# A change to a kernel

A Trainium2 kernel in raw Bass. Each change is traced through the code before it is run; then its result is given, and at the end why.

## The inputs

From the reference program:

~~~python
kernel_name = 'mk_gps_d2_gnn_r16_dc8b11'
~~~

The reference program's inputs, by name, type and shape:

~~~text
x: float32 [6250, 256]
src: int32 [106250]
dst: int32 [106250]
edge_attr_4: float32 [106250, 4]
edge_attr_8: float32 [106250, 8]
node_vec1: float32 [6250, 1]
L0_gnn_W: float32 [256, 256]
L0_gnn_att_src: float32 [4, 64]
L0_gnn_att_dst: float32 [4, 64]
L0_gnn_bias: float32 [256]
L0_mix_w_qkv: float32 [256, 768]
L0_mix_b_qkv: float32 [768]
L0_mix_kln_g: float32 [32]
L0_mix_kln_b: float32 [32]
L0_mix_vln_g: float32 [32]
L0_mix_vln_b: float32 [32]
L0_mix_w1: float32 [256, 256]
L0_mix_b1: float32 [256]
L0_mix_w2: float32 [256, 256]
L0_mix_b2: float32 [256]
L0_ffn_Wr: float32 [256, 8]
L0_ffn_br: float32 [8]
L0_ffn_W1: float32 [8, 256, 512]
L0_ffn_b1: float32 [8, 512]
L0_ffn_W2: float32 [8, 512, 256]
L0_ffn_b2: float32 [8, 256]
L0_ffn_gamma: float32 [256]
L0_ffn_beta: float32 [256]
L1_gnn_sc_w0: float32 [64, 64]
L1_gnn_sc_w1: float32 [64, 64]
L1_gnn_lin1_w0: float32 [64, 64]
L1_gnn_lin1_w1: float32 [64, 64]
L1_gnn_fc_w1: float32 [8, 64]
L1_gnn_fc_w2: float32 [64, 256]
L1_gnn_lin2_w00: float32 [64, 64]
L1_gnn_lin2_w01: float32 [64, 64]
L1_gnn_lin2_w10: float32 [64, 64]
L1_gnn_lin2_w11: float32 [64, 64]
L1_mix_Wqkv: float32 [1536, 256]
L1_mix_Wout: float32 [256, 512]
L1_mix_bout: float32 [256]
L1_ffn_attention_mask: float32 [8, 1, 1, 256]
L1_ffn_wr: float32 [256, 1]
L1_ffn_br: float32 [1]
L1_ffn_w1: float32 [256, 1024]
L1_ffn_b1: float32 [1024]
L1_ffn_w2: float32 [1024, 256]
L1_ffn_b2: float32 [256]
~~~

## The kernel

This version passes the check below. Parts that the changes do not touch are left out, as marked.

~~~python
from contextlib import ExitStack, contextmanager
import concourse.bass as bass
from concourse import mybir
F32 = mybir.dt.float32
I32 = mybir.dt.int32
BF16 = mybir.dt.bfloat16
U32 = mybir.dt.uint32
U16 = mybir.dt.uint16
ALU = mybir.AluOpType
ACT = mybir.ActivationFunctionType
AX = mybir.AxisListType
N = 6250
C = 256
R = 125
TILES = N // R
CH = 2 * R
CHUNKS = N // CH
E = 106250
P = 128
GT = 5
# ... lines 21 to 25 left out
SLOTS = 6
AHEAD = 3
W = 64
# ... lines 29 to 54 left out
def hold(eng, sem, value):
    eng.wait_ge(sem, value)
    eng.nop(nofuse=True)
# ... lines 58 to 70 left out
        last = nc.vector.tensor_scalar(xn[:, t, :], x[:, t, :], rn[:, t, 0:1], rn[:, t, 1:2], ALU.mult, ALU.add)
    return last
def front0(env):
    nc, a, sem, ident, ones, stats = (env[k] for k in ("nc", "a", "sem", "ident", "ones", "stats"))
# ... lines 75 to 80 left out
    with ExitStack() as ctx:
        sb = lambda n, s, d=F32: ctx.enter_context(nc.sbuf_tensor("f0_" + n, s, d))
        pb = lambda n, s: ctx.enter_context(nc.psum_tensor("f0_" + n, s, F32))
# ... lines 84 to 134 left out
        s_acc = sem("f0_accumulated")
# ... lines 136 to 178 left out
        with nc.Block() as block:
# ... lines 180 to 209 left out
            def _(v):
# ... lines 211 to 219 left out
                def step(u, s, lo, hi):
# ... lines 221 to 243 left out
                    if lo >= 1:
                        v.wait_ge(s_acc, 2 * u)
                    for t in range(2):
# ... lines 247 to 252 left out
                        nc.vector.tensor_tensor(
                            out=kvn[:, t, 258:514].rearrange("p (h d) -> p h d", d=HD),
                            in0=kvt[:, t, C:2 * C].rearrange("p (h d) -> p h d", d=HD),
                            in1=ri[:, t, 8:16].unsqueeze(2).broadcast_to([R, 8, HD]), op=ALU.mult).then_inc(s_kvn, 1)
# ... lines 257 to 297 left out
            def _(pe):
# ... lines 299 to 325 left out
                def sums(u, s):
                    for t in range(2):
                        i = 2 * u + t
                        pe.wait_ge(s_kvn, i + 1)
                        for g in range(2):
                            nc.tensor.matmul(pS[:, 129 * g:129 * g + 129], kvn[:, t, 258 + 128 * g:386 + 128 * g],
                                             kvn[:, t, 129 * g:129 * g + 129], start=False, stop=False,
                                             skip_group_check=True)
                        for g in range(2):
                            last = nc.tensor.matmul(pK[:, g:g + 1], kvn[:, t, 129 * g:129 * g + 128], ones[0:R, 0:1],
                                                    start=False, stop=False, skip_group_check=True)
                        last.then_inc(s_acc, 1)
# ... lines 338 to 372 left out
        with nc.Block() as block:
# ... lines 374 to 384 left out
            def _(pe):
# ... lines 386 to 413 left out
                nc.tensor.transpose(pT[0:8, 1, 0:R], amax[:, :], ident[0:R, 0:R]).then_inc(s_f["amT"], 1)
                pe.wait_ge(s_f["am1"], 1)
                nc.tensor.transpose(pT[0:1, 1, 128:136], am1[:, :], ident[0:8, 0:8]).then_inc(s_f["amr"], 1)
# ... lines 417 to 510 left out
def edge_indices(env):
    nc, a, sem, ident = (env[k] for k in ("nc", "a", "sem", "ident"))
    srcI, dstRel, baseF, spanI = (env[k] for k in ("srcI", "dstRel", "baseF", "spanI"))
    with ExitStack() as ctx:
        sb = lambda n, s, d=F32: ctx.enter_context(nc.sbuf_tensor("ei_" + n, s, d))
# ... lines 516 to 524 left out
        sp_ = sb("sp", [1, GROUPS])
# ... lines 526 to 530 left out
        with nc.Block() as block:
            @block.sync
            def _(sp):
# ... lines 534 to 545 left out
                sp.dma_start(gB[:, :], gd[0:1, :].broadcast_to([P, GROUPS])).then_inc(s_row, 16)
# ... lines 547 to 588 left out
def edge_passes(env, layer, iotaW, zero, one_pass, dma_sems, sems):
# ... lines 590 to 592 left out
    with nc.Block() as block:
        @block.gpsimd
        def _(pool):
            nc.gpsimd.iota(iotaI[:, :], pattern=[[1, W]], base=0, channel_multiplier=0).then_inc(s_i, 1)
# ... lines 597 to 623 left out
def edges0(env, acc, den):
    nc, sem, ident = (env[k] for k in ("nc", "sem", "ident"))
    srcI, baseI = env["srcI"], env["baseI"]
    with ExitStack() as ctx:
        sb = lambda n, s, d=F32: ctx.enter_context(nc.sbuf_tensor("e0_" + n, s, d))
        pb = lambda n, s: ctx.enter_context(nc.psum_tensor("e0_" + n, s, F32))
# ... lines 630 to 632 left out
        oh = sb("oh", [P, SLOTS, GT, W])
# ... lines 634 to 637 left out
        us = sb("us", [128, 2, TAB0])
        eye2 = sb("eye2", [128, W])
        pT = pb("pT", [W, 1024])
        pE = pb("pE", [P, 2, 512])
        pU = pb("pU", [128, 2, 512])
        pF = pb("pF", [128, 2, 512])
        s_gat = env["s_rows"]
        s_dw = [sem(f"e0_dw{i}") for i in range(SLOTS)]
        s_ix, s_oh, s_T, s_ohT, s_E, s_lg, s_ed, s_p, s_msg, s_acc, s_us, s_flip, s_add = (
            sem("e0_" + n) for n in ("ix", "oh", "T", "ohT", "E", "logits", "exponents", "p", "msg", "acc", "copied",
                                     "flip", "added"))
        with nc.Block() as block:
            @block.vector
            def _(v):
                nc.vector.tensor_tensor(out=eye2[:, :], in0=ident[:, 0:W], in1=ident[:, W:2 * W], op=ALU.add)
                v.drain()
        def one_pass():
            with nc.Block() as block:
# ... lines 656 to 666 left out
                def _(sp):
                    def step(g, s, lo, hi):
# ... lines 669 to 671 left out
                        sp.dma_start(dw[:, s, :], env["dst_tab"][bass.ds(base, W), :]).then_inc(s_dw[s], 16)
                    sweep(sp, GROUPS, step, SLOTS, AHEAD)
                @block.scalar
                def _(act):
                    def stage(g, s, lo):
                        if lo >= SLOTS:
                            hold(act, s_msg, g - SLOTS + 1)
# ... lines 679 to 686 left out
                    def copied(g, s, lo):
                        if lo >= 2:
                            hold(act, s_flip, g - 1)
                        hold(act, s_acc, g + 1)
                        nc.scalar.copy(us[:, s % 2, :], pU[:, s % 2, 0:TAB0]).then_inc(s_us, 1)
                    def step(g, s, lo, hi):
# ... lines 693 to 699 left out
                        if lo >= 3:
                            hold(act, s_acc, g - 2)
# ... lines 702 to 712 left out
                def _(v):
                    def hots(g, s, lo):
                        if lo >= SLOTS:
                            v.wait_ge(s_acc, g - SLOTS + 1)
                        one_hots(nc, env, env["iotaW"][:, :], oh[:, s, :, :], g).then_inc(s_oh, 1)
                    def add(g, s):
                        base = v.value_load(baseI[0:1, bass.ds(g, 1)], min_val=0, max_val=N)
                        v.wait_ge(s_flip, g + 1)
                        w = acc[:, :, bass.ds(base, W)]
                        nc.vector.tensor_tensor(out=w, in0=w,
                                                in1=pF[:, s % 2, 0:2 * W].rearrange("p (k n) -> p k n", k=2), op=ALU.add)
                        w = den[:, bass.ds(base, W)]
                        nc.vector.tensor_tensor(out=w, in0=w, in1=pF[0:H0, s % 2, 2 * W:3 * W], op=ALU.add).then_inc(s_add, 1)
# ... lines 726 to 747 left out
                    def messages(g, s, lo):
                        v.wait_ge(s_p, g + 1)
                        nc.vector.tensor_tensor(
                            out=msg[:, s % 3, :, 0:C].rearrange("p j (h c) -> p j h c", h=H0),
                            in0=rows[:, s, :, 0:C].rearrange("p j (h c) -> p j h c", h=H0),
                            in1=msg[:, s % 3, :, C:TAB0].unsqueeze(3).broadcast_to([P, GT, H0, D0]), op=ALU.mult)\
                          .then_inc(s_msg, 1)
# ... lines 755 to 773 left out
                def _(pe):
                    def turn(g, s, lo):
                        if lo >= 1:
                            pe.wait_ge(s_ohT, g)
                        hold(pe, s_oh, g + 1)
                        for j in range(GT):
                            last = nc.tensor.transpose(pT[:, P * j:P * (j + 1)], oh[:, s, j, :], ident[:, :])
# ... lines 781 to 790 left out
                    def sums(g, s, lo):
                        pe.wait_ge(s_msg, g + 1)
                        if lo >= 2:
                            pe.wait_ge(s_us, g - 1)
                        for j in range(GT):
                            h = W * (j % 2)
                            last = nc.tensor.matmul(pU[h:h + W, s % 2, 0:TAB0], oh[:, s, j, :], msg[:, s % 3, j, :],
                                                    start=j < 2, stop=j >= GT - 2)
                        last.then_inc(s_acc, 1)
                    def flip(g, s, lo):
                        pe.wait_ge(s_us, g + 1)
                        if lo >= 2:
                            pe.wait_ge(s_add, g - 1)
                        for k in range(2):
                            nc.tensor.matmul(pF[:, s % 2, k * W:k * W + W], us[:, s % 2, 128 * k:128 * k + 128],
                                             eye2[:, :], start=True, stop=True)
                        nc.tensor.matmul(pF[0:H0, s % 2, 2 * W:3 * W], us[:, s % 2, C:TAB0], eye2[:, :],
                                         start=True, stop=True).then_inc(s_flip, 1)
                    def step(g, s, lo, hi):
# ... lines 810 to 815 left out
                        if lo >= 2:
                            sums(g - 2, (s - 2) % SLOTS, lo - 2)
# ... lines 818 to 821 left out
                        if lo == GROUPS - 1:
                            sums(g - 1, (s - 1) % SLOTS, lo - 1)
                            flip(g - 2, s, lo)
                            sums(g, s, lo)
# ... lines 826 to 828 left out
        edge_passes(env, 0, env["iotaW"][:, :], [acc[:, :, :], den[:, :]], one_pass, s_gat,
                    s_dw + [s_ix, s_oh, s_T, s_ohT, s_E, s_lg, s_ed, s_p, s_msg, s_acc, s_us, s_flip, s_add])
def row_bc(ap, parts):
    return ap.rearrange("(o n) -> o n", o=1).broadcast_to([parts, ap.shape[0]])
def back0(env, acc, den):
    nc, a, sem, ident, ones, stats = (env[k] for k in ("nc", "a", "sem", "ident", "ones", "stats"))
# ... lines 835 to 837 left out
    with ExitStack() as ctx:
        sb = lambda n, s, d=F32: ctx.enter_context(nc.sbuf_tensor("b0_" + n, s, d))
        pb = lambda n, s: ctx.enter_context(nc.psum_tensor("b0_" + n, s, F32))
        w2 = sb("w2", [128, 2, C])
# ... lines 842 to 845 left out
        us = sb("us", [128, 2, 2, CH])
# ... lines 847 to 859 left out
        pU, pN, pH, pO, pT = (pb("pU", [R, 2, 512]), pb("pN", [R, 512]), pb("pH", [128, 512]), pb("pO", [R, 2, 512]),
                              pb("pT", [128, 512]))
        pSum = pb("pSum", [128, 512])
# ... lines 863 to 866 left out
        s_us, s_U, s_H, s_g, s_O, s_x1, s_var, s_rstd, s_rn, s_xn1, s_T, s_xT, s_dn, s_rd, s_sum, s_sc, s_xx = (
            sem("b0_" + n) for n in ("sums", "U", "H", "gelu", "O", "x1", "var", "rstd", "scales", "xn1", "T", "xT", "den",
                                     "read", "xsum", "xscale", "xx"))
        with nc.Block() as block:
            @block.sync
            def _(sp):
                sp.dma_start(w2[:, :, :], a["L0_mix_w2"].rearrange("(k p) n -> p k n", p=128)).then_inc(s_w, 16)
# ... lines 874 to 888 left out
        with nc.Block() as block:
# ... lines 890 to 916 left out
            def _(act):
                def pick(u, s, lo):
                    if lo >= 2:
                        hold(act, s_U, u - 1)
                    nc.scalar.copy(us[:, s, :, :], acc[:, :, bass.ds(u * CH, CH)])
                    nc.scalar.copy(ds_[:, s, :], den[:, bass.ds(u * CH, CH)]).then_inc(s_us, 1)
# ... lines 923 to 974 left out
            def _(v):
# ... lines 976 to 985 left out
                def step(u, s, lo, hi):
# ... lines 987 to 994 left out
                    nc.vector.tensor_tensor(
                        out=ya[:, :, :].rearrange("p t (h c) -> p t h c", h=H0),
                        in0=ht[:, s, :, 0:C].rearrange("p t (h c) -> p t h c", h=H0),
                        in1=pself[:, bass.ds(u * 2, 2), :].unsqueeze(3).broadcast_to([R, 2, H0, D0]), op=ALU.mult)
                    v.drain()
                    nc.vector.reciprocal(dn[:, :, :], dn[:, :, :])
                    nc.vector.tensor_tensor(out=yb[:, :, :], in0=ya[:, :, :],
                                            in1=pU[:, s, :].rearrange("p (t c) -> p t c", t=2), op=ALU.add)
# ... lines 1003 to 1005 left out
                    nc.vector.tensor_tensor(
                        out=ya[:, :, :].rearrange("p t (h c) -> p t h c", h=H0),
                        in0=yb[:, :, :].rearrange("p t (h c) -> p t h c", h=H0),
                        in1=dn[:, :, :].unsqueeze(3).broadcast_to([R, 2, H0, D0]), op=ALU.mult)
# ... lines 1010 to 1026 left out
            def _(pe):
                def front(u, s, lo):
                    pe.wait_ge(s_us, u + 1)
                    if lo >= 2:
                        pe.wait_ge(s_rd, u - 1)
                    for t in range(2):
                        for k in range(2):
                            nc.tensor.transpose(pU[:, s, t * C + 128 * k:t * C + 128 * k + 128],
                                                us[:, s, k, t * R:t * R + R], ident[:, :])
                    if lo >= 1:
                        hold(pe, s_dn, u)
                    for t in range(2):
                        last = nc.tensor.transpose(pN[:, t * H0:t * H0 + H0], ds_[:, s, t * R:t * R + R],
                                                   ident[0:H0, 0:H0])
# ... lines 1041 to 1049 left out
                def turn(u, s, lo):
# ... lines 1051 to 1053 left out
                    for k in range(2):
                        for t in range(2):
                            last = nc.tensor.transpose(pT[:, k * CH + t * R:k * CH + t * R + R],
                                                       xn1[:, s, t, 128 * k:128 * k + 128], ident[0:R, 0:R])
# ... lines 1058 to 1063 left out
                def step(u, s, lo, hi):
# ... lines 1065 to 1071 left out
                    for t in range(2):
                        for f in range(2):
                            last = nc.tensor.matmul(pO[:, s, t * C:(t + 1) * C], gT[:, f, t * R:t * R + R], w2[:, f, :],
# ... lines 1075 to 1091 left out
def ffn0(env):
    nc, a, sem, ident, ones, stats = (env[k] for k in ("nc", "a", "sem", "ident", "ones", "stats"))
    cv = env["chunk_view"]
    x1_v, x2_v = cv(env["x_d"][0]), cv(env["x_d"][1])
    NF = 2 * F0 // 128
    with ExitStack() as ctx:
        sb = lambda n, s, d=F32: ctx.enter_context(nc.sbuf_tensor("m_" + n, s, d))
        pb = lambda n, s: ctx.enter_context(nc.psum_tensor("m_" + n, s, F32))
        w1 = sb("w1", [128, 2, 2, F0])
        w2 = sb("w2", [128, NF, C])
# ... lines 1102 to 1112 left out
        hT = sb("hT", [128, 2, NF, CH])
# ... lines 1114 to 1122 left out
        pH, pO, pT = pb("pH", [128, NF // 2, 512]), pb("pO", [R, 512]), pb("pT", [128, 512])
# ... lines 1124 to 1129 left out
        with nc.Block() as block:
            @block.sync
            def _(sp):
# ... lines 1133 to 1138 left out
                for j in range(2):
# ... lines 1140 to 1143 left out
                    sp.dma_start(w2[:, j * NF // 2:(j + 1) * NF // 2, :],
# ... lines 1145 to 1147 left out
                    sp.dma_start(b2[:, j, :], a["L0_ffn_b2"][ix].broadcast_to([R, C])).then_inc(s_w, 16)
# ... lines 1149 to 1167 left out
            def _(v):
# ... lines 1169 to 1208 left out
                for j in range(2):
                    w = w2[:, j * NF // 2:(j + 1) * NF // 2, :]
# ... lines 1211 to 1216 left out
        with nc.Block() as block:
# ... lines 1218 to 1241 left out
            def _(act):
# ... lines 1243 to 1247 left out
                def step(u, s, lo, hi):
                    if lo >= 2:
                        hold(act, s_O, u - 1)
                    for f in range(NF):
                        if f % 2 == 0:
                            hold(act, s_H, NF // 2 * u + f // 2 + 1)
                        x = nc.scalar.activation(hT[:, s % 2, f, :], pH[:, f // 2, (f % 2) * CH:(f % 2 + 1) * CH], ACT.Gelu,
# ... lines 1255 to 1272 left out
            def _(v):
                def step(u, q, lo, hi):
# ... lines 1275 to 1282 left out
                    nc.vector.tensor_tensor(out=ya[:, :, :], in0=xnb[:, :, :],
                                            in1=b2[:, 0, :].unsqueeze(1).broadcast_to([R, 2, C]), op=ALU.add)
# ... lines 1285 to 1293 left out
                    nc.vector.tensor_tensor(out=yb[:, :, :], in0=ya[:, :, :],
                                            in1=gam[:, 0, :].unsqueeze(1).broadcast_to([R, 2, C]), op=ALU.mult)
                    nc.vector.tensor_tensor(out=xnb[:, :, :], in0=x1[:, q, :, :],
                                            in1=gam[:, 1, :].unsqueeze(1).broadcast_to([R, 2, C]), op=ALU.add)
# ... lines 1298 to 1311 left out
            def _(pe):
# ... lines 1313 to 1324 left out
                def output(u, s, lo):
                    if lo >= 1:
                        pe.wait_ge(s_Or, u)
                    for t in range(2):
                        for f in range(NF):
                            if t == 0 and f % 2 == 0:
                                pe.wait_ge(s_g, NF // 2 * u + f // 2 + 1)
                            last = nc.tensor.matmul(pO[:, t * C:(t + 1) * C], hT[:, s % 2, f, t * R:t * R + R], w2[:, f, :],
                                                    start=f == 0, stop=f == NF - 1)
                    last.then_inc(s_O, 1)
                def turn(u, s, lo):
# ... lines 1336 to 1338 left out
                    for k in range(2):
                        for t in range(2):
                            last = nc.tensor.transpose(pT[:, k * CH + t * R:k * CH + t * R + R],
                                                       xn2[:, s, t, 128 * k:128 * k + 128], ident[0:R, 0:R])
# ... lines 1343 to 1354 left out
def front1(env):
    nc, a, sem, ident, ones = (env[k] for k in ("nc", "a", "sem", "ident", "ones"))
# ... lines 1357 to 1360 left out
    with ExitStack() as ctx:
        sb = lambda n, s, d=F32: ctx.enter_context(nc.sbuf_tensor("f1_" + n, s, d))
# ... lines 1363 to 1380 left out
        pb = lambda n, s: ctx.enter_context(nc.psum_tensor("f1_" + n, s, F32))
        pA, pKV, pY, pS = pb("pA", [128, 2, 512]), pb("pKV", [128, 4, 512]), pb("pY", [R, 512]), pb("pS", [128, 512])
# ... lines 1383 to 1385 left out
        s_kv, s_sq, s_ss, s_sd, s_kvn, s_acc, s_Y, s_row = (
# ... lines 1387 to 1389 left out
        with nc.Block() as block:
# ... lines 1391 to 1416 left out
            def _(pe):
                pe.wait_ge(s_kvw, 32)
                pe.wait_ge(s_m, 2)
                for n in range(6):
                    if n >= 2:
                        pe.wait_ge(s_tc, n - 1)
                    for i in range(4):
# ... lines 1424 to 1427 left out
                        else:
                            last = nc.tensor.transpose(to, wo[:, i % 2, 128 * (2 * (n - 4) + i // 2):
                                                              128 * (2 * (n - 4) + i // 2) + 128], ident[:, :])
                    last.then_inc(s_t, 1)
            @block.vector
            def _(v):
                v.wait_ge(s_m, 1)
                nc.vector.scalar_tensor_tensor(out=centre[:, :], in0=mask[:, :], scalar=-1.0 / 64, in1=ident[:, :],
# ... lines 1436 to 1444 left out
        with nc.Block() as block:
# ... lines 1446 to 1462 left out
            def _(pe):
                def sums(u, t):
                    i = u * 2 + t
                    pe.wait_ge(s_kvn, 2 * i + 2)
                    for g in range(4):
                        last = nc.tensor.matmul(pS[:, 128 * g:128 * g + 128], kvn[:, t, HID + 128 * g:HID + 128 * g + 128],
                                                kvn[:, t, 128 * g:128 * g + 128], start=False, stop=False,
                                                skip_group_check=True)
                    last.then_inc(s_acc, 1)
                def step(u, s, lo, hi):
                    pe.wait_ge(s_ld[s], (u // 2 + 1) * 16)
                    for t in range(2):
# ... lines 1475 to 1482 left out
                        if t == 0:
# ... lines 1484 to 1490 left out
                            if lo >= 1:
                                sums(u - 1, 0)
                        elif lo >= 1:
                            sums(u - 1, 1)
# ... lines 1495 to 1497 left out
                sums(CHUNKS - 1, 0)
                sums(CHUNKS - 1, 1)
# ... lines 1500 to 1521 left out
            def _(v):
                def normalize(u, h, lo):
# ... lines 1524 to 1527 left out
                    if lo >= 1:
                        v.wait_ge(s_acc, u * 2 + t - 1)
                    nc.vector.tensor_tensor(
                        out=kvn[:, t, HID * b:HID * b + HID].rearrange("p (h d) -> p h d", d=64),
                        in0=pKV[0:R, h, :].rearrange("p (h d) -> p h d", d=64),
                        in1=ri[:, b, :].unsqueeze(2).broadcast_to([R, 8, 64]), op=ALU.mult).then_inc(s_kvn, 1)
# ... lines 1534 to 1571 left out
def vector_rows():
    runs = []
    for c in range(3):
        for k in range(2):
            us = [u for u in range(64) if (64 + 3 * u + c) // 128 == k]
            runs.append((k, (64 + 3 * us[0] + c) % 128, c, us[0], len(us)))
    return runs
def edges1(env, z):
    nc, a, sem, ident = (env[k] for k in ("nc", "a", "sem", "ident"))
    srcI, baseI = env["srcI"], env["baseI"]
    PAIRS = (GT + 1) // 2
    with ExitStack() as ctx:
        sb = lambda n, s, d=F32: ctx.enter_context(nc.sbuf_tensor("e1_" + n, s, d))
        pb = lambda n, s: ctx.enter_context(nc.psum_tensor("e1_" + n, s, F32))
        ix = sb("ix", [P, SLOTS, GT], I32)
        rows = sb("rows", [P, 3, GT, C])
        es = sb("es", [P, SLOTS, GT, 8])
# ... lines 1589 to 1603 stand in the diff
        s_ix, s_T, s_esT, s_F, s_h, s_W, s_msg, s_oh, s_acc, s_us, s_flip, s_add = (
            sem("e1_" + n) for n in ("ix", "T", "esT", "F", "silu", "W", "msg", "oh", "acc", "copied", "flip", "added"))
        SILU_NORM = 1.679
        blk = lambda s, j, i: msg[:, s, j, :, :].rearrange("p b c -> p (b c)")[:, 64 * i:64 * i + 64]
        with nc.Block() as block:
# ... lines 1609 to 1615 stand in the diff
            @block.sync
            def _(sp):
                sp.wait_ge(s_wz, 1)
                for j in range(GT):
                    sp.dma_start(w1[8 * j:8 * j + 8, j // 2, 64 * (j % 2):64 * (j % 2) + 64], a["L1_gnn_fc_w1"])\
# ... lines 1621 to 1634 stand in the diff
        es_t, ea_t = (a[n][FULL * GE:E].rearrange("(p j) f -> p (j f)", j=GT) for n in ("edge_attr_8", "edge_attr_4"))
        def one_pass():
            with nc.Block() as block:
                @block.gpsimd
                def _(pool):
                    def step(g, s, lo, hi):
                        hold(pool, s_ix, g + 1)
                        for j in range(GT):
                            nc.gpsimd.indirect_dma_start(
                                out=rows[:, s % 3, j, :], out_offset=None, in_=env["tab1"],
                                in_offset=bass.IndirectOffsetOnAxis(ap=ix[:, s, j:j + 1], axis=0))\
# ... lines 1646 to 1648 left out
                def _(sp):
                    def step(g, s, lo, hi):
                        if lo >= SLOTS:
                            sp.wait_ge(s_T, g - SLOTS + 1)
                            sp.wait_ge(s_oh, g - SLOTS + 1)
# ... lines 1654 to 1658 left out
                def _(act):
                    def stage(g, s, lo):
                        if lo >= 3:
                            hold(act, s_msg, PAIRS * (g - 2))
                        nc.scalar.copy(ix[:, s, :], srcI[:, bass.ds(g * GT, GT)]).then_inc(s_ix, 1)
                    def front(g, s, lo):
# ... lines 1665 to 1668 left out
                        if lo >= 2:
                            hold(act, s_W, PAIRS * (g - 1))
                        hold(act, s_F, g + 1)
                        nc.scalar.activation(hT[:, s % 2, :, :],
                                             pH[:, 0:128 * PAIRS].rearrange("p (i e) -> p i e", e=128)[:, :, 0:P],
                                             ACT.Silu, scale=8.0 ** -0.5).then_inc(s_h, 1)
                    def copied(g, s, lo):
                        if lo >= 2:
                            hold(act, s_flip, g - 1)
                        hold(act, s_acc, g + 1)
                        nc.scalar.copy(us[:, s % 2, :], pU[:, s % 2, :]).then_inc(s_us, 1)
# ... lines 1680 to 1685 left out
                            stage(g + 2, (s + 2) % SLOTS, lo + 2)
                        if hi <= GROUPS - 2:
                            front(g + 1, (s + 1) % SLOTS, lo + 1)
                        if lo >= 1:
                            copied(g - 1, s + 1, lo - 1)
                        if lo == GROUPS - 1:
                            copied(g, s, lo)
                    sweep(act, GROUPS, step, SLOTS, AHEAD)
                @block.vector
                def _(v):
                    def add(g, s):
# ... lines 1697 to 1723 stand in the diff
                            for j in range(n):
                                last = nc.vector.tensor_tensor(
                                    out=m[:, j, :, 1:4, :], in0=wa[:, j, :, 1:2, :].broadcast_to([P, 2, 3, 64]),
# ... lines 1727 to 1734 stand in the diff
                                add(g - i, s + i)
                            v.drain()
                    sweep(v, GROUPS, step, SLOTS, AHEAD)
                @block.tensor
                def _(pe):
                    def front(g, s, lo):
                        if lo >= 1:
                            pe.wait_ge(s_h, g)
                        hold(pe, s_es[s], (g // SLOTS + 1) * 32)
                        nc.tensor.transpose(pT, es[:, s, :, :].rearrange("p j f -> p (j f)"), ident[:, :])\
                          .then_inc(s_T, 1)
                    def first(g, s):
                        hold(pe, s_esT, g + 1)
                        for i in range(PAIRS):
                            last = nc.tensor.matmul(pH[:, P * i:P * (i + 1)], w1[:, i, :], esT[:, s % 2, :],
                                                    start=True, stop=True)
# ... lines 1751 to 1768 stand in the diff
                                    h = W * (j % 2 if j < GT - 1 else c in (1, 2))
# ... lines 1770 to 1786 stand in the diff
                            front(0, 0, 0)
                            first(0, 0)
                        if hi <= GROUPS - 2:
                            front(g + 1, (s + 1) % SLOTS, lo + 1)
                        second(g, s, lo)
                        if hi <= GROUPS - 2:
# ... lines 1793 to 1800 stand in the diff
                            flip(g, s, lo)
                    sweep(pe, GROUPS, step, SLOTS, AHEAD)
        edge_passes(env, 1, iota, [z[:, :, :]], one_pass, s_gat,
                    s_es + [s_ix, s_T, s_esT, s_F, s_h, s_W, s_msg, s_oh, s_acc, s_us, s_flip, s_add])
def back1_loads(env, sp):
    a, s_w = env["a"], env["s_b1w"]
    sc_w, lin2, w1011 = env["b1_sc"], env["b1_lin2"], env["b1_w1011"]
    for r in range(2):
        for i, n in enumerate(("L1_gnn_lin2_w10", "L1_gnn_lin2_w11")):
            sp.dma_start(w1011[64 * r:64 * r + 64, i, :], a[n]).then_inc(s_w, 16)
    sp.dma_start(sc_w[0:64, 0, 0:64], a["L1_gnn_sc_w0"]).then_inc(s_w, 16)
    sp.dma_start(lin2[0:64, 0, 0:64], a["L1_gnn_lin2_w00"]).then_inc(s_w, 16)
# ... lines 1813 to 1816 left out
def back1(env, z):
    nc, a, sem, ident, stats, attr = (env[k] for k in ("nc", "a", "sem", "ident", "stats", "attr"))
# ... lines 1819 to 1822 left out
    with ExitStack() as ctx:
        sb = lambda n, s, d=F32: ctx.enter_context(nc.sbuf_tensor("b1_" + n, s, d))
        pb = lambda n, s: ctx.enter_context(nc.psum_tensor("b1_" + n, s, F32))
# ... lines 1826 to 1840 left out
        pA, pB = pb("pA", [R, 2, 512]), pb("pB", [R, 2, 512])
# ... lines 1842 to 1847 left out
        with nc.Block() as block:
# ... lines 1849 to 1853 left out
            def _(sp):
                sp.dma_start(bout[:, :], row_bc(a["L1_mix_bout"], R)).then_inc(s_w, 16)
                sp.dma_start(wr[:, :], a["L1_ffn_wr"].rearrange("k o -> o k").broadcast_to([R, C])).then_inc(s_w, 16)
                sp.dma_start(br[:, :], a["L1_ffn_br"].rearrange("(o n) -> o n", o=1).broadcast_to([R, 1])).then_inc(s_w, 16)
# ... lines 1858 to 1870 left out
        with nc.Block() as block:
# ... lines 1872 to 1919 left out
            def _(v):
                def step(u, s, lo, hi):
                    v.wait_ge(s_ld[s], (u // 2 + 1) * 48)
                    nc.vector.tensor_tensor(out=ya[:, :, :], in0=xt[:, s, :, :],
                                            in1=bout[:, :].unsqueeze(1).broadcast_to([R, 2, C]), op=ALU.add)
# ... lines 1925 to 1938 left out
                    nc.vector.tensor_tensor(out=pr[:, :, :], in0=xn[:, s, :, :],
                                            in1=wr[:, :].unsqueeze(1).broadcast_to([R, 2, C]), op=ALU.mult)
# ... lines 1941 to 1969 left out
def ffn1(env):
    nc, a, sem, ident, ones, wsel = (env[k] for k in ("nc", "a", "sem", "ident", "ones", "wsel"))
    NF = F1 // 128
# ... lines 1973 to 1978 left out
    with ExitStack() as ctx:
        sb = lambda n, s, d=F32: ctx.enter_context(nc.sbuf_tensor("o_" + n, s, d))
        pb = lambda n, s: ctx.enter_context(nc.psum_tensor("o_" + n, s, F32))
        w1 = sb("w1", [128, 2, F1])
        w2 = sb("w2", [128, NF, C])
        b1 = sb("b1", [128, NF])
        b2 = sb("b2", [R, C])
        before = sb("before", [R, R])
# ... lines 1987 to 1997 left out
        last_ = sb("last", [R, 1 + TILES])
# ... lines 1999 to 2007 left out
        pI, pF = sb("p_i", [R, 1], I32), sb("p_f", [R, 1])
# ... lines 2009 to 2018 left out
        hT = sb("hT", [128, 2, NF, CH])
        yo = sb("yo", [R, 4, 2, C])
        ot = sb("ot", [R, 2, 2, C])
        pH, pO, pS = pb("pH", [128, NF // 2, 512]), pb("pO", [R, 2, 512]), pb("pS", [R, 512])
        pT = pb("pT", [128, 512])
# ... lines 2024 to 2028 left out
        def select(v):
# ... lines 2030 to 2048 left out
            for n in range(ROUNDS):
# ... lines 2050 to 2053 left out
                tt(out=cmp_[:, :, :], in0=k.unsqueeze(1).broadcast_to([R, LADDER, TILES]),
                   in1=thr[:, :].unsqueeze(2).broadcast_to([R, LADDER, TILES]), op=ALU.is_ge)
# ... lines 2056 to 2102 left out
            for f, i in ((steps, stepI), (col, colI), (tF, tI), (pF, pI)):
# ... lines 2104 to 2110 left out
            tt(out=ge[:, :, :], in0=pos[:, :].unsqueeze(2).broadcast_to([R, TILES, CT + 1]),
               in1=steps[:, :].unsqueeze(1).broadcast_to([R, TILES, CT + 1]), op=ALU.is_ge)
# ... lines 2113 to 2117 left out
            ts(rhs[:, :, 1, :], oneB[:, :, :], pF[:, 0:1], None, ALU.mult)
            for i, by in ((0, tF[:, :]), (2, cpart[:, 0, :]), (3, cpart[:, 1, :]), (4, cpart[:, 2, :])):
                tt(out=rhs[:, :, i, :], in0=oneB[:, :, :], in1=by.unsqueeze(2).broadcast_to([R, TILES, CT]), op=ALU.mult)
            v.drain()
            for b in range(TILES // AT):
                if b >= 2:
                    v.wait_ge(s_B, b - 1)
                tt(out=oneA[:, b % 2, :, :], in0=place[:, b * AT:(b + 1) * AT].unsqueeze(2).broadcast_to([R, AT, R]),
                   in1=col[:, :].unsqueeze(1).broadcast_to([R, AT, R]), op=ALU.is_equal).then_inc(s_A, 1)
# ... lines 2127 to 2149 left out
        with nc.Block() as block:
            @block.sync
            def _(sp):
                sp.dma_start(w1[:, :, :], a["L1_ffn_w1"].rearrange("(k p) f -> p k f", p=128)).then_inc(s_w, 16)
                sp.dma_start(b1[:, :], a["L1_ffn_b1"].rearrange("(f p) -> p f", p=128)).then_inc(s_w, 16)
                sp.dma_start(w2[:, :, :], a["L1_ffn_w2"].rearrange("(f p) n -> p f n", p=128)).then_inc(s_w, 16)
# ... lines 2156 to 2158 left out
            def _(pool):
                nc.gpsimd.iota(rungI[:, :], pattern=[[1, LADDER]], base=1, channel_multiplier=0).then_inc(s_rung, 1)
                nc.gpsimd.iota(stepI[:, :], pattern=[[R, CT + 1]], base=0, channel_multiplier=0)
                nc.gpsimd.iota(colI[:, :], pattern=[[1, R]], base=0, channel_multiplier=0)
                nc.gpsimd.iota(tI[:, :], pattern=[[1, TILES]], base=0, channel_multiplier=0)
                nc.gpsimd.iota(pI[:, :], pattern=[[1, 1]], base=0, channel_multiplier=1)
# ... lines 2165 to 2191 left out
        with nc.Block() as block:
# ... lines 2193 to 2216 left out
            def _(act):
# ... lines 2218 to 2231 left out
                def step(u, s, lo, hi):
                    if lo == 0:
                        inputs(0, 0, 0)
                    for f in range(NF):
# ... lines 2236 to 2238 left out
                        x = nc.scalar.activation(hT[:, s % 2, f, 0:n], pH[:, f // 2, (f % 2) * CH:(f % 2) * CH + n],
# ... lines 2240 to 2250 left out
            def _(pe):
                def turn(u, s, lo):
# ... lines 2253 to 2255 left out
                    for k in range(2):
                        for t in range(tiles(lo)):
                            last = nc.tensor.transpose(pT[:, k * CH + t * R:k * CH + t * R + R],
                                                       xg[:, s, t, 128 * k:128 * k + 128], ident[0:R, 0:R])
# ... lines 2260 to 2272 left out
                def step(u, s, lo, hi):
# ... lines 2274 to 2281 left out
                    for t in range(tiles(lo)):
                        for f in range(NF):
                            if t == 0 and f % 2 == 0:
                                pe.wait_ge(s_g, NF // 2 * u + f // 2 + 1)
                            last = nc.tensor.matmul(pO[:, s % 2, t * C:(t + 1) * C], hT[:, s % 2, f, t * R:t * R + R],
                                                    w2[:, f, :], start=f == 0, stop=f == NF - 1)
# ... lines 2288 to 2292 left out
            def _(v):
# ... lines 2294 to 2298 left out
                def step(u, s, lo, hi):
# ... lines 2300 to 2305 left out
                    nc.vector.tensor_tensor(out=y, in0=y, in1=b2[:, :].unsqueeze(1).broadcast_to([R, n, C]), op=ALU.add)
                    v.drain()
                    nc.vector.tensor_tensor(out=y, in0=y, in1=cw[:, 0, bass.ds(u * 2, n)].unsqueeze(2)
                                            .broadcast_to([R, n, C]), op=ALU.mult)
# ... lines 2310 to 2338 left out
def gps_kernel(nc, a, out):
# ... lines 2340 to 2343 left out
    with nc.allow_non_contiguous_dma(reason="bias columns and rows of a strided weight"), ExitStack() as ctx:
        sb = lambda n, s, d=F32: ctx.enter_context(nc.sbuf_tensor(n, s, d))
        env = dict(
# ... lines 2347 to 2354 left out
            ident=sb("ident", [128, 128]), ones=sb("ones", [128, 128]), zeros=sb("zeros", [1, 512]),
# ... lines 2356 to 2363 left out
            iotaI=sb("iota_i", [P, W], I32), iotaW=sb("iota", [P, W]))
        env["s_rows"] = [ctx.enter_context(nc.semaphore(f"edge_rows{i}")) for i in range(SLOTS)]
        ident, ones, zeros = env["ident"], env["ones"], env["zeros"]
        with phase(env):
            s_zero = env["sem"]("const_zeroed")
            with nc.Block() as block:
                @block.gpsimd
                def _(pool):
                    nc.gpsimd.memset(ident[:, :], 0.0).then_inc(s_zero, 1)
# ... lines 2373 to 2375 left out
                    nc.gpsimd.affine_select(out=ident[:, :], in_=ident[:, :], compare_op=ALU.not_equal, fill=1.0,
# ... lines 2377 to 2420 left out
~~~

## The check

Each version is built for the chip and then run in the instruction-level simulator with its race detector on. The run must end, and the outputs must be finite and agree with the reference within bounds. A version can fail by a data race, a semaphore race, a deadlock, NaN or inf, wrong values, a read of memory that it has not written, or a refusal by the build. The simulator fills memory that was never written with NaN and refuses most reads of bytes that still belong to an earlier tile. The race detector takes semaphore waits and drains, with what follows from them, as order. Queue order serves between TensorE's matmuls and transposes, except in the row-tile case below; on another engine it does not order a compute instruction's write after an earlier compute instruction's read, whatever the distance. It also counts as data races, when nothing orders them, two engines on one PSUM bank and 32-partition quadrant, reads included; two matmuls from different row tiles of one tiling mode into one bank and quadrant; and two Pool instructions in which different Q7 cores both read or both write the same 16 partitions, the cores being counted from each operand's start partition. A wait on an engine's compute instruction covers its earlier compute instructions. Most reads of SBUF or PSUM bytes last written under another tensor's name are refused, padding included.

## Change 1, to the kernel above

~~~diff
--- before.py
+++ after.py
@@ -1589,15 +1589,16 @@
         ea = sb("ea", [P, SLOTS, GT, 4])
         esT = sb("esT", [8 * GT, 2, P])
         w1 = sb("w1", [8 * GT, PAIRS, 128])
-        w2 = sb("w2", [128, 2, C])
+        w2 = sb("w2", [128, C])
         hT = sb("hT", [128, 2, PAIRS, P])
-        oh = sb("oh", [P, 2, GT, 4, W])
+        oh = sb("oh", [P, 3, GT, 4, W])
+        eye2 = sb("eye2", [128, W])
         msg = sb("msg", [P, 2, GT, 8, 64])
         us = sb("us", [128, 2, 512])
         pH = pb("pH", [128, 512])
         pT = pH[0:8 * GT, P * PAIRS:P * (PAIRS + 1)]
-        pW, pU, pF, pI = pb("pW", [P, 3, 512]), pb("pU", [128, 2, 512]), pb("pF", [128, 512]), pb("pI", [P, 512])
-        iota = pI[:, 0:W]
+        pW, pL, pU = pb("pW", [P, 4, 512]), pb("pL", [P, 512]), pb("pU", [128, 2, 512])
+        iota = pL[:, C:C + W]
         s_wt, s_wz = sem("e1_weights"), sem("e1_zeroed")
         s_gat = env["s_rows"]
         s_es = [sem(f"e1_es{i}") for i in range(SLOTS)]
@@ -1609,7 +1610,6 @@
             @block.gpsimd
             def _(pool):
                 nc.gpsimd.memset(w1[:, :, :], 0.0)
-                nc.gpsimd.memset(w2[:, :, :], 0.0)
                 for t in (env["b1_sc"], env["b1_lin2"]):
                     nc.gpsimd.memset(t[:, :, :], 0.0)
                 pool.drain().then_inc(s_wz, 1)
@@ -1621,14 +1621,15 @@
                       .then_inc(s_wt, 16)
                 for r in range(2):
                     for i, b in enumerate((0, 3, 2, 1)):
-                        sp.dma_start(w2[64 * r:64 * r + 64, r, 64 * i:64 * i + 64],
+                        sp.dma_start(w2[64 * r:64 * r + 64, 64 * i:64 * i + 64],
                                      a["L1_gnn_fc_w2"][:, 64 * b:64 * b + 64]).then_inc(s_wt, 16)
                 back1_loads(env, sp)
                 sp.wait_ge(s_wt, 16 * (GT + 8))
         with nc.Block() as block:
             @block.vector
             def _(v):
-                nc.vector.tensor_scalar(w2[:, :, :], w2[:, :, :], SILU_NORM / 8.0, None, ALU.mult)
+                nc.vector.tensor_scalar(w2[:, :], w2[:, :], SILU_NORM / 8.0, None, ALU.mult)
+                nc.vector.tensor_tensor(out=eye2[:, :], in0=ident[:, 0:W], in1=ident[:, W:2 * W], op=ALU.add)
                 v.drain()
         es_v, ea_v = (a[n][0:FULL * GE].rearrange("(g p j) f -> g p (j f)", j=GT, p=P)
                       for n in ("edge_attr_8", "edge_attr_4"))
@@ -1697,27 +1698,32 @@
                         base = v.value_load(baseI[0:1, bass.ds(g, 1)], min_val=0, max_val=N)
                         v.wait_ge(s_flip, g + 1)
                         w = z[:, :, bass.ds(base, W)]
-                        f = pF[:, :].rearrange("p (k h n) -> p k h n", k=4, h=2)
-                        nc.vector.tensor_tensor(out=w, in0=w, in1=f[:, :, 0, :], op=ALU.add)
-                        v.drain()
-                        nc.vector.tensor_tensor(out=w, in0=w, in1=f[:, :, 1, :], op=ALU.add).then_inc(s_add, 1)
+                        nc.vector.tensor_tensor(out=w, in0=w, in1=pU[:, s % 2, 0:4 * W].rearrange("p (k n) -> p k n", k=4),
+                                                op=ALU.add).then_inc(s_add, 1)
                     def step(g, s, lo, hi):
-                        if lo >= 2:
-                            v.wait_ge(s_acc, g - 1)
+                        if lo >= 4:
+                            v.wait_ge(s_add, g - 3)
+                        if lo >= 3:
+                            add(g - 3, s + 1)
                         v.wait_ge(s_es[s], (g // SLOTS + 1) * 32)
+                        if lo >= 3:
+                            v.wait_ge(s_acc, g - 2)
                         for j in range(GT):
                             last = nc.vector.scalar_tensor_tensor(
-                                out=oh[:, s % 2, j, :, :], in0=iota.unsqueeze(1).broadcast_to([P, 4, W]),
+                                out=oh[:, s % 3, j, :, :], in0=iota.unsqueeze(1).broadcast_to([P, 4, W]),
                                 scalar=env["dstRel"][:, bass.ds(g * GT + j, 1)],
                                 in1=ea[:, s, j, :].unsqueeze(2).broadcast_to([P, 4, W]),
                                 op0=ALU.is_equal, op1=ALU.mult)
                         last.then_inc(s_oh, 1)
+                        if lo >= 2:
+                            v.wait_ge(s_acc, g - 1)
                         v.wait_ge(s_gat[s], (g // SLOTS + 1) * 16 * GT)
                         for i in range(PAIRS):
                             n = min(2, GT - 2 * i)
                             js = slice(2 * i, 2 * i + n)
                             v.wait_ge(s_W, g * PAIRS + i + 1)
-                            wa = pW[:, i, 0:256 * n].rearrange("p (j b q c) -> p j b q c", j=n, b=2, q=2)
+                            wp = pW[:, 2 * i:2 * i + 2, 0:C] if n == 2 else pL[:, 0:C].unsqueeze(1)
+                            wa = wp.rearrange("p j (b q c) -> p j b q c", b=2, q=2)
                             m = msg[:, s % 2, js, :, :].rearrange("p j (b q) c -> p j b q c", b=2)
                             x0 = rows[:, s % 3, js, 0:64].unsqueeze(2).broadcast_to([P, n, 2, 64])
                             nc.vector.tensor_tensor(out=m[:, :, :, 0, :], in0=wa[:, :, :, 0, :], in1=x0, op=ALU.mult)
@@ -1727,8 +1733,6 @@
                                     in1=rows[:, s % 3, 2 * i + j, 64:256].rearrange("p (q c) -> p q c", q=3).unsqueeze(1)
                                     .broadcast_to([P, 2, 3, 64]), op=ALU.mult)
                             last.then_inc(s_msg, 1)
-                        if lo >= 3:
-                            add(g - 3, s + 1)
                         if lo == GROUPS - 1:
                             for i in (2, 1, 0):
                                 v.drain()
@@ -1751,18 +1755,24 @@
                         last.then_inc(s_F, 1)
                     def second(g, s, lo):
                         pe.wait_ge(s_h, g + 1)
-                        for j in range(GT):
-                            if lo >= 1 and j % 2 == 0:
-                                pe.wait_ge(s_msg, (g - 1) * PAIRS + j // 2 + 1)
-                            last = nc.tensor.matmul(pW[:, j // 2, 256 * (j % 2):256 * (j % 2) + 256],
-                                                    hT[:, s % 2, j // 2, :], w2[:, j % 2, :], start=True, stop=True)
-                            if j % 2 or j == GT - 1:
-                                last.then_inc(s_W, 1)
+                        for i in range(2):
+                            if lo >= 1:
+                                pe.wait_ge(s_msg, (g - 1) * PAIRS + i + 1)
+                            for r in range(2):
+                                last = nc.tensor.matmul(pW[:, 2 * i + r, 0:C], hT[64 * r:64 * r + 64, s % 2, i, :],
+                                                        w2[64 * r:64 * r + 64, :], start=True, stop=True)
+                            last.then_inc(s_W, 1)
+                    def final(g, s, lo):
+                        if lo >= 1:
+                            pe.wait_ge(s_msg, g * PAIRS)
+                        pe.wait_ge(s_oh, g + 1)
+                        nc.tensor.matmul(pL[:, 0:C], hT[0:64, s % 2, 2, :], w2[0:64, :], start=True, stop=True)\
+                          .then_inc(s_W, 1)
                     def sums(g, s, lo):
                         pe.wait_ge(s_msg, (g + 1) * PAIRS)
                         pe.wait_ge(s_oh, g + 1)
                         if lo >= 2:
-                            hold(pe, s_us, g - 1)
+                            hold(pe, s_add, g - 1)
                         for pair in range(0, GT, 2):
                             for c in range(4):
                                 for j in range(pair, min(pair + 2, GT)):
@@ -1770,17 +1780,15 @@
                                     m = msg[:, s % 2, j, :, :]
                                     u8 = pU[h:h + W, s % 2, :].rearrange("p (b c) -> p b c", b=8)
                                     last = nc.tensor.matmul(
-                                        u8[:, 0:4, :] if c == 0 else u8[:, 3 + c:8:4 - c, :], oh[:, s % 2, j, c, :],
+                                        u8[:, 0:4, :] if c == 0 else u8[:, 3 + c:8:4 - c, :], oh[:, s % 3, j, c, :],
                                         m[:, 0:4, :] if c == 0 else m[:, 4:5 + c:c, :],
                                         start=pair + c == 0, stop=j == GT - 1 and c >= 2, skip_group_check=True)
                         last.then_inc(s_acc, 1)
                     def flip(g, s, lo):
                         pe.wait_ge(s_us, g + 1)
-                        if lo >= 1:
-                            pe.wait_ge(s_add, g)
                         for k in range(4):
-                            last = nc.tensor.transpose(pF[:, 128 * k:128 * k + 128],
-                                                       us[:, s % 2, 128 * k:128 * k + 128], ident[:, :])
+                            last = nc.tensor.matmul(pU[:, s % 2, W * k:W * k + W], us[:, s % 2, 128 * k:128 * k + 128],
+                                                    eye2[:, :], start=True, stop=True)
                         last.then_inc(s_flip, 1)
                     def step(g, s, lo, hi):
                         if lo == 0:
@@ -1793,8 +1801,9 @@
                             first(g + 1, s + 1)
                         if lo >= 2:
                             flip(g - 2, s, lo - 2)
+                        final(g, s, lo)
                         if lo >= 1:
-                            sums(g - 1, s + 1, lo - 1)
+                            sums(g - 1, s + 2, lo - 1)
                         if lo == GROUPS - 1:
                             flip(g - 1, s + 1, lo)
                             sums(g, s, lo)
~~~

### Trace

1. Hunks, in order.
- Allocation: `w2` becomes [128, C]; `oh` gets 3 slots; new `eye2`; PSUM is `pH` (1 bank), `pW` (4), `pL` (1), `pU` (2); `pF`, `pI` go; `iota = pL[:, C:C + W]`.
- Pool: the `w2` memset goes.
- SP: `w2` loads fill 64 x 64 blocks without the `r` axis.
- Vector setup: scale of `w2`; `eye2` from `ident`.
- Vector `add`/`step`: one add out of `pU`; `add(g - 3)` moves first; new waits on `s_add`, `s_acc`; `oh` slot `s % 3`; `wa` from `pW` or `pL`.
- The old `add(g - 3)` call goes.
- PE `second`: 64-row matmuls; new `final` into `pL`; `sums` holds on `s_add`.
- `sums` reads `oh[:, s % 3]`; `flip` is a matmul into `pU`, its `s_add` wait goes.
- PE `step`: `final` added; `sums(g - 1, s + 2, ...)`.

2. Space and writers. PSUM: 1 + 4 + 1 + 2 = 8 banks, the limit. `w2`: r = 0, 1 and i = 0..3 cover 128 x 256; 5 + 8 DMAs match `16 * (GT + 8)`. The removed memset carried no wait; the drain still raises `s_wz`. `eye2` is written and drained before `one_pass`. `oh` grows by 5 x 4 x 64 x 4 = 5120 bytes; the SBUF total cannot be formed. The copy of `iota` into `pL[:, 256:320]` lies in `edge_passes`, left out.

3. Slot arithmetic. With `SLOTS = 6`, `(s + 2) % 3 == (s - 1) % 3`, but is `s % 2` kept? `(s + 2) % 2 == s % 2`, which is the parity of g, not of g - 1. Before, `sums(g - 1, s + 1)` gave parity (g - 1) % 2. Inside `sums`, `msg[:, s % 2, j]` and `pU[h:h + W, s % 2]` still use `s % 2`. At g = 1, s = 1 the call is `sums(0, 3, 0)`: `oh[:, 0]` is right, `msg[:, 1]` and `pU[:, 1]` are not. Vector wrote group 0 to `msg[:, 0]`.

4. Follow step 3 on the first trips. PE step 1 issues `second(1)`, `final(1)` (raising `s_W` to 4, 5, 6), then `sums(0, 3, 0)` with `pe.wait_ge(s_msg, 3)` and `pe.wait_ge(s_oh, 1)`. It reads `msg[:, 1]`. The first writer of `msg[:, 1]` is Vector step 1, pair i after `v.wait_ge(s_W, 3 + i + 1)`, raising `s_msg` to 4, 5, 6. PE has waited only for `s_msg >= 3` at this point (`second(1)` waits 1 and 2, `final(1)` waits 3). `v.wait_ge(s_acc, g - 1)` applies only for `lo >= 2`. So the PE read of `msg[:, 1]` and the Vector writes of it are ordered in neither direction, on any schedule. Whether it shows as a race or as a read of unwritten bytes depends on timing: `sums` starts with j = 0, 1, c = 0, reading blocks 0:4 of `msg[:, 1, 0]`.

5. Timing of that first read. PE reaches `final(1)` only after `s_msg >= 3` and `pe.wait_ge(s_oh, 2)`. Vector raises `s_oh` to 2 at the end of its five one-hot instructions of step 1, then passes `s_gat[1]` and `s_W >= 4` (already raised by `second(1)`) and starts writing `msg[:, 1, 0:2]` with three instructions: 256, 384 and 384 elements a partition out of PSUM. PE issues one matmul, `final(1)`, then at once the read of `msg[:, 1, 0, 0:4]`. Blocks 1:4 come from the second Vector instruction, so the PE read probably meets some bytes before they are written and some (block 0) while or after the first instruction writes them. `msg` is a new tensor `e1_msg` with no printed earlier writer: those bytes are unwritten or last written under another name. Both a refused read and a race are open; j = 4 is certainly not ready, since its writer waits for `final(1)` and two earlier pairs.

6. Earlier faults, PE step 0? `second(0)`: row tiles 0:64 and 64:128 write `pW[:, 2i]` and `pW[:, 2i + 1]`, different banks. Across groups each bank keeps its r, so no bank sees two row tiles. `final` uses rows 0:64 into `pL` alone. The Trainium skill, "PSUM — Partial Sum Buffer", states that different row tiles may not share a bank at once; here none do. `lhsT` and `rhs` both start at partition 64r, output [128, 256]: legal. `last.then_inc(s_W, 1)` sits on r = 1, and a wait covers the earlier r = 0 matmul.

7. Bank `pL`, shared by `iota` reads and `final` writes. `final(g)` waits `s_oh >= g + 1` (one-hots of g done) and `s_msg >= 3g` (reads of `pL[:, 0:C]` by g - 1 done). One-hots of g + 1 follow Vector's `wait_ge(s_W, 3g + 3)`. Closed by those three waits. `start=True` clears bits, not data, so `iota` survives.

8. `pW` reuse: `second(g)` pair i waits `s_msg >= 3(g - 1) + i + 1`, the reader of those two banks. `hT` reuse: `hold(act, s_W, PAIRS * (g - 1))` counts `final(g - 2)` as increment 3(g - 1); the count of three per group stands.

9. Deadlock on the early trips? Vector step 0 needs `s_W` 1..3, given by `second(0)`, `final(0)` after `s_oh >= 1`. Vector step 3 `add(0)` needs `s_flip >= 1`, from PE step 2, which needs `s_us >= 1`, from `copied(0)` after `s_acc >= 1`. PE step 3 `sums(2)` holds `s_add >= 1`, and `final(3)` needs `s_oh >= 4`, which follows `add(0)`. No cycle forms among the printed waits.

10. Later consequences of step 3. `sums(0)` writes `pU[:, 1]` while `copied(0)` reads `pU[:, 0]`, which no printed line has written in this phase. In PE step 2, `flip(0)` writes `pU[:, 0]`, then `sums(1, 4, 1)` writes the same bank with no hold (`lo >= 2` is false) while `add(0)` reads it: a bank conflict. All come after step 4. In the last trip `sums(g, s, lo)` has the right slots.

11. `flip` values: `us^T @ eye2` adds partition halves p and p + 64, the sum the two old adds formed; output [128, 64] per k. The single PSUM input of `add` is legal.

12. Weighing. No build refusal appears in the printed lines. The first certain fault is `sums(0, 3, 0)` reading `msg[:, 1]` with only `s_msg >= 3`. Vector's first write of that slot is issued on the same trigger, `s_oh` reaching 2, and overlaps the bytes read, with no order. The read needs a semaphore hop and one matmul, while Vector needs two instructions to fill blocks 0:4, so the read most likely finds bytes not yet written under `e1_msg`. The forecast is a refused read of unwritten memory, with a data race on the same access close behind.

Verdict before the run: it reads memory that it has not written, or goes out of bounds (chance of passing: 1 in 100).

### Result

The version read memory that it had not written, or went out of bounds.

~~~text
RuntimeError: Attempt to read data for psum tensor e1_pU (id: 27) accessed memory that's potentially conflicting with
  - b0_pT (line 840, 
~~~

## Trying a fix

Steps 3 and 10 found it. The refused `e1_pU` read is most likely `copied(0)` on `pU[:, 0]`, never written in this phase; 840 is the `pb` line that named `b0_pT`. The repair needs one slot right modulo 2 and 3: `(s - 1) % SLOTS`.

~~~diff
--- before.py
+++ after.py
@@ -1804,5 +1804,5 @@
                         final(g, s, lo)
                         if lo >= 1:
-                            sums(g - 1, s + 2, lo - 1)
+                            sums(g - 1, (s - 1) % SLOTS, lo - 1)
                         if lo == GROUPS - 1:
                             flip(g - 1, s + 1, lo)
~~~

With `SLOTS = 6`, the true slot of group g - 1 selects its `oh`, `msg` and `pU` copies together. `sums(0)` then fills `pU[:, 0]` before `copied(0)`, and `sums(g)` waits through `s_add` for the add that read its bank. The printed waits form no cycle, and PSUM stays at eight banks. The left-out copy into `iota`, the SBUF total and a race hidden by the early stop remain as risks, which look small. Chance of passing: 87 in 100.

The patched version passed the check.

The run confirms that the slot argument alone kept this version from passing; the patched version was not run on a chip. The message names `e1_pU` and not the instruction. Of its printed readers, `copied` and `add`, `copied(0)` comes first, because `add(0)` waits through `flip(0)` for it, and no printed line writes `pU[:, 0]` before it. The patch cures the fault: `(s - 1) % SLOTS` is the slot of group g - 1 for `oh`, `msg` and `pU` alike. It adds no wait and gives up no part of the change. No other printed call needs mending.

## Why change 1 failed

Inside `sums` one slot argument serves buffers of two depths, so it must be right modulo both. Before the change `oh`, `msg` and `pU` had two slots each, and `s + 1` sufficed. The check refuses most reads of bytes last written under another name.

The code settles that a chip would be harmed: `copied(0)` takes stale PSUM contents, `flip(0)` flips them, and `add(0)` adds into `z` either that result or what `sums(1)` writes over it with no order. One-hots of g - 1 meet messages of g or older contents.

The trace in hindsight. Step 3 decided the case: `(s + 2) % 2` has the parity of g. Step 10 named the read that fits the message, `copied(0)` on `pU[:, 0]`, but the forecast did not use it. Step 12 is wrong in placing the refused read on `e1_msg`: the refused tensor is `e1_pU`. Step 5's timing was a guess, and so is its statement that j = 4 is "certainly not ready": the access is unordered, so the waits do not settle it. The unordered access of step 4 and the bank conflict of step 10 vanish with the right slot. Steps 2 and 9 rested partly on left-out lines; the patched version settles space, operand legality and deadlock for the simulator.

To carry over. When one buffer's slot count changes and a single slot argument indexes buffers of different depths, check the caller's offset against every modulus used inside the callee, on the first trip, and name the writer of each slot read.
